# A change to a kernel

A Trainium2 kernel in raw Bass. Each change is traced through the code before it is run; then its result is given, and at the end why.

## The inputs

From the reference program:

~~~python
kernel_name = 'mk_gnn_preln_d1_gnn_r64_26ff06'
~~~

The reference program's inputs, by name, type and shape:

~~~text
x: float32 [100000, 64]
src: int32 [25000]
dst: int32 [25000]
edge_attr_4: float32 [25000, 4]
L0_gnn_deg_hist: float32 [11]
L0_gnn_weight: float32 [1, 64, 64]
L0_gnn_W_e: float32 [3, 64]
L0_gnn_b_e: float32 [64]
L0_gnn_W_pre: float32 [192, 64]
L0_gnn_b_pre: float32 [64]
L0_gnn_W_post: float32 [832, 64]
L0_gnn_b_post: float32 [64]
L0_gnn_W_ih: float32 [192, 64]
L0_gnn_W_hh: float32 [192, 64]
L0_gnn_b_ih: float32 [192]
L0_gnn_b_hh: float32 [192]
~~~

## The kernel

This version passes the check below. Parts that the changes do not touch are left out, as marked.

~~~python
import concourse.bass as bass
from concourse import mybir
from contextlib import ExitStack
NODES, C, EDGES = 100000, 64, 25000
P = 128
BLOCKS = 25
GROUPS = 32
ROWS = P * GROUPS
STRIDE = (NODES - ROWS) // (BLOCKS - 1)
CHUNKS = 4
GC = GROUPS // CHUNKS
TILES = 8
EB = P * TILES
HALF = EB // 2
TH = TILES // 2
ALL_TILES = BLOCKS * TILES
EDGES_PADDED = BLOCKS * EB
RC = EDGES_PADDED // P
OUT_OF_RANGE = 1 << 20
BIG = 1.5e38
EPS = 1e-5
# ... lines 22 to 28 stand in the diff
        self.j, self.off = j, off
    def times(self, per, plus=0):
        c = per * self.off + plus
        return c if self.j is None else self.j * (2 * per) + c
    def pair(self, per):
        c = per * (self.off // 2 + 1)
        return c if self.j is None else self.j * per + c
    def next(self, n=1):
        return At(self.j, self.off + n)
    @property
    def par(self):
        return self.off % 2
def wait(e, sem, value):
    if isinstance(value, int) and value <= 0:
        return
    e.wait_ge(sem, value)
def gnn_kernel(nc, x, gidx, key_l, next_l, key_r, prev_r, key_b, attr_r, ew_l, ident, w_t, w_pre, w_post,
               wih_t, whh_t, we_t, b_pre, b_post, bih_c, bhh_c, bih_r, bhh_r, deg_hist, out):
    f32, bf16, i32 = mybir.dt.float32, mybir.dt.bfloat16, mybir.dt.int32
    ALU, ACT, AX = mybir.AluOpType, mybir.ActivationFunctionType, mybir.AxisListType.X
    ctx = ExitStack()
    with ctx:
        def sb(name, shape, dt=f32):
            return ctx.enter_context(nc.sbuf_tensor(name, shape, dt))
        def pb(name, shape):
            return ctx.enter_context(nc.psum_tensor(name, shape, f32))
        def sem(name):
# ... lines 56 to 63 left out
        GIDX = sb("GIDX", [P, ALL_TILES * 2], i32)
        SIDX = sb("SIDX", [P, ALL_TILES], i32)
        COEFS = sb("COEFS", [P, ALL_TILES, 4])
# ... lines 67 to 78 left out
        X = [sb(f"X{i}", [P, GROUPS, C]) for i in range(2)]
        XN = [sb(f"XN{i}", [P, GROUPS, C]) for i in range(2)]
        SQ = sb("SQ", [P, GROUPS, C])
# ... lines 82 to 89 left out
        SUM = sb("SUM", [P, GROUPS + 2 * TILES])
        MEAN = sb("MEAN", [P, GROUPS + 2 * TILES])
        SSQ = sb("SSQ", [P, GROUPS + 2 * TILES])
        VAR = sb("VAR", [P, GROUPS + 2 * TILES])
        RSTD = sb("RSTD", [P, GROUPS + 2 * TILES])
        IX = [sb(f"IX{i}", [P, 2 * TILES], i32) for i in range(2)]
# ... lines 96 to 102 stand in the diff
        COEF = [sb(f"COEF{i}", [P, TILES, 4]) for i in range(2)]
        VTS = sb("VTS", [P, EB])
        H = sb("H", [P, HALF])
        CAP = sb("CAP", [P, HALF])
        S = sb("S", [P, EB])
        MX = [sb(f"MX{i}", [P, EB]) for i in range(2)]
        MS = sb("MS", [P, TILES, 2 * C])
        M2 = sb("M2", [P, TILES, C])
        MST = sb("MST", [P, EB])
        T1 = sb("T1", [P, TH, 2 * C])
        OS = sb("OS", [P, TH, C])
        HOT = sb("HOT", [P, EB])
        RZ = sb("RZ", [P, TILES, 2 * C])
        TG = sb("TG", [P, TH, C])
        UG = sb("UG", [P, TILES, C])
        NG = sb("NG", [P, TILES, C])
        DG = sb("DG", [P, TILES, C])
        RES = [sb(f"RES{i}", [P, TILES, C]) for i in range(2)]
        SIX = [sb(f"SIX{i}", [P, TILES], i32) for i in range(2)]
# ... lines 122 to 179 left out
        ILG = sb("ILG", [P, ALL_TILES])
        NOEDGE = sb("NOEDGE", [P, 8])
        M1D = sb("M1D", [C, 2, C])
        names = """setup_loaded ident_loaded zeroed flags_made iota_made logs_ready split_saved split_loaded
# ... lines 184 to 193 stand in the diff
        def rows(t, start):
            return t[bass.ds(start, ROWS), :].rearrange("(p g) c -> p g c", p=P)
        loads = [
            (KR[:, :], key_r), (PR[:, :], prev_r), (AR_IN[:, :, :], attr_r), (KL[:, :], key_l), (NL[:, :], next_l),
            (KB, key_b), (GIDX[:, :], gidx), (EW[:, :], ew_l), (DH[:, :], deg_hist.partition_broadcast(P)),
# ... lines 199 to 207 left out
        for k in range(3):
            base = C + 4 * C * k
            cols = slice(C * k, C * k + C)
            loads += [(OW1[0:C, cols], w_post[base:base + C, :]), (OW1[C:P, cols], w_post[base + 3 * C:base + 4 * C, :]),
                      (OW2[0:C, cols], w_post[base + 2 * C:base + 3 * C, :]), (OW2[C:P, cols], w_post[base + C:base + 2 * C, :]),
# ... lines 213 to 218 stand in the diff
            for to, of in loads:
                sp.dma_start(to, of).then_inc(q["setup_loaded"], 16)
            sp.dma_start(X[0][:, :, :], rows(x, 0)).then_inc(x_loaded[0], 16)
# ... lines 222 to 231 left out
            sp.wait_ge(q["late_made"], 1)
            sp.dma_start(late_cell, LATEI[:, :]).then_inc(q["late_saved"], 16)
            sp.wait_ge(q["late_saved"], 16)
            sp.dma_start(LATE[0:1, 0:BLOCKS], late_cell.rearrange("b a -> a b")).then_inc(q["late_loaded"], 16)
# ... lines 236 to 242 left out
            for j in range(PARTS):
                for i in range(PARTS):
                    at = (j * PARTS + i) * AR
                    sp.dma_start(WAUG[at:at + AR, 0:C], wau_rows[:, j, :]).then_inc(q["split_loaded"], 16)
# ... lines 247 to 253 left out
            def load_attributes(b):
                start = b.times(EB)
                start = start if isinstance(start, int) else sp.snap(start)
                wait(sp, q["qk_done"], b.next(-1).times(2))
# ... lines 258 to 263 left out
            def step(i, more=True):
                here = i.times(STRIDE)
                here = here if isinstance(here, int) else sp.snap(here)
                if i.j is not None or i.off > 0:
                    sp.wait_ge(stored[1 - i.par], i.next(-1).pair(16))
                    sp.sem_inc(q["blocks_final"], 1)
                if more:
                    then = i.next().times(STRIDE)
                    then = then if isinstance(then, int) else sp.snap(then)
                    sp.dma_start(X[1 - i.par][:, :, :], rows(x, then)).then_inc(x_loaded[1 - i.par], 16)
                    load_attributes(i.next())
                sp.wait_ge(q["out_done"], i.times(CHUNKS, CHUNKS))
                sp.dma_start(rows(out, here), X[i.par][:, :, :]).then_inc(stored[i.par], 16)
            step(At(None, 0))
            step(At(None, 1))
            with sp.Fori(0, (BLOCKS - 3) // 2) as j:
                step(At(j, 2))
                step(At(j, 3))
            step(At(None, BLOCKS - 1), more=False)
            sp.wait_ge(stored[0], At(None, BLOCKS - 1).pair(16))
            sp.sem_inc(q["blocks_final"], 1)
        @block.gpsimd
        def _(pool):
# ... lines 287 to 303 left out
                      allow_small_or_imprecise_dtypes=True).then_inc(q["iota_made"], 1)
            pool.wait_ge(q["setup_loaded"], SETUP_LOADS)
            pool.wait_ge(q["tables_ready"], 1)
# ... lines 307 to 340 stand in the diff
                    pool.indirect_dma_start(
                        out, bass.IndirectOffsetOnAxis(index[:, t:t + 1], 0), results[:, t, :], None,
                        bounds_check=bound, oob_is_err=False).then_inc(done, 16)
            def send(b):
                number = b.times(1)
                number = number if isinstance(number, int) else pool.snap(number)
                with pool.If(any_late > 0):
                    for t in range(TILES):
                        pool.dma_start(parked[bass.ds(number, 1), :, C * t:C * t + C].rearrange("a p c -> p (a c)"),
# ... lines 350 to 368 stand in the diff
                with pool.Fori(0, BLOCKS) as b:
                    at = pool.snap(b * TILES)
                    pool.tensor_copy(SIX[0][:, :], SIDX[:, bass.ds(at, TILES)]).then_inc(q["park_index"], 1)
# ... lines 372 to 383 stand in the diff
        def _(dve):
            done = [0]
            base = [At(None, 0), 0]
# ... lines 387 to 389 left out
            def settle():
                dve.wait_ge(q["chain"], base[0].times(PER_STEP, base[1] + done[0]))
            def link(ins):
                chained(ins)
                settle()
            tt, ts, stt, copy = dve.tensor_tensor, dve.tensor_scalar, dve.scalar_tensor_tensor, dve.tensor_copy
            dve.wait_ge(q["setup_loaded"], SETUP_LOADS)
            dve.wait_ge(q["iota_made"], 1)
            copy(W2[:, :], KR[:, :])
            link(copy(LOC[:, :], PR[:, :]))
            link(tt(W2[:, :], W2[:, :], LOC[:, :], ALU.is_equal))
            copy(KEEP[:, :], W2[:, :]).then_inc(q["flags_made"], 1)
            ew_r = AR_IN[:, 3, :]
            for k in range(3):
                tt(AE[:, k, :], AR_IN[:, k, :], ew_r, ALU.mult)
            copy(AE[:, 3, :], ew_r)
            link(dve.memset(AE[:, 4, :], 1.0))
            for i in range(PARTS):
                link(copy(APART[:, i, :, :], AE[:, :, :]))
                if i < PARTS - 1:
                    link(tt(AE[:, :, :], AE[:, :, :], APART[:, i, :, :], ALU.subtract))
            dve.sem_inc(q["flags_made"], 1)
# ... lines 412 to 414 left out
            copy(LAST[:, :], LOC[:, RC - 1:RC]).then_inc(q["prep_ready"], 1)
# ... lines 416 to 418 left out
            dve.sem_inc(q["prep_ready"], 1)
# ... lines 420 to 422 left out
            ts(CNT_R[:, :], W2[:, :], -1.0, 1.0, ALU.mult, ALU.add).then_inc(q["flags_made"], 1)
# ... lines 424 to 431 left out
            copy(LATEI[:, :], LATEC[:, 2:3]).then_inc(q["late_made"], 1)
            dve.wait_ge(q["late_loaded"], 16)
            dve.tensor_reduce(LATE[:, BLOCKS:BLOCKS + 1], LATE[:, 0:BLOCKS - 3], AX, ALU.max).then_inc(q["any_late"], 1)
# ... lines 435 to 459 left out
            dve.sem_inc(q["prep_ready"], 1)
# ... lines 461 to 464 left out
            dve.sem_inc(q["flags_made"], 1)
# ... lines 466 to 469 left out
            dve.sem_inc(q["flags_made"], 1)
            dve.wait_ge(q["prep"], 4)
            link(tt(BV[:, :], TOUT[0:C, 0:1], BPC[:, :], ALU.add))
            dve.sem_inc(q["prep_ready"], 1)
            for g in range(2):
                for h in range(2):
                    r = slice(C * h, C * h + C)
                    tt(DW[r, g, r], TIN[r, C * g:C * g + C], WHH2[r, C * g:C * g + C], ALU.add)
                copy(SW[C:P, C * g:C * g + C], WIH2[C:P, C * g:C * g + C])
                tt(SW[0:C, C * g:C * g + C], TIN[0:C, C * g:C * g + C], WHH2[0:C, C * g:C * g + C], ALU.add)
            for h in range(2):
                r = slice(C * h, C * h + C)
                copy(DW[r, 2, r], WHH2[r, 2 * C:3 * C])
                copy(DW[r, 3, r], TIN[r, 2 * C:3 * C])
            copy(SW[0:C, 2 * C:3 * C], WHH2[0:C, 2 * C:3 * C])
            copy(SW[0:C, 3 * C:4 * C], TIN[0:C, 2 * C:3 * C])
            link(copy(SW[C:P, 3 * C:4 * C], WIH2[C:P, 2 * C:3 * C]))
            dve.wait_ge(q["prep"], 5)
            tt(DB[:, 0:2], EP[:, 0:2], BIC[:, 0:2], ALU.add)
            copy(DB[:, 2:3], BHC[:, 2:3])
            link(tt(DB[:, 3:4], EP[:, 2:3], BIC[:, 2:3], ALU.add))
            dve.wait_ge(q["split_loaded"], 16 * 11)
            link(copy(WAUG[:, C:P], WAUG[:, 0:C]))
            link(ts(WAUG[:, C:P], WAUG[:, 0:C], -1.0, None, ALU.mult))
            dve.wait_ge(q["prep"], 6)
            copy(W0[:, 0:RC // 2], GATE[:, 0, 0:RC // 2])
            link(copy(W0[:, RC // 2:RC], GATE[:, 0, P:P + RC // 2]))
            dve.sem_inc(q["prep_ready"], 1)
            copy(COEFS[:, :, 3], EW[:, :])
            dve.reciprocal(COEFS[:, :, 0], W0[:, :])
            dve.wait_ge(q["logs_ready"], 2)
            dve.reciprocal(ILG[:, :], LG[:, :])
            link(ts(COEFS[:, :, 1], LG[:, :], IAVG[:, 0:1], None, ALU.mult))
# ... lines 503 to 547 stand in the diff
                link(stt(T[:, :], GATE[:, 2, :], DB[:, 2:3], SR[c % 2][:, :], ALU.add, ALU.mult))
                dve.wait_ge(q["gates_done"], i.times(4 * CHUNKS, 4 * c + 4))
                wait(dve, q["tanh_d"], i.times(CHUNKS, c - 1))
                tt(U[c % 2][:, :], T[:, :], GATE[:, 3, :], ALU.add).then_inc(q["t_u"], 1)
            def mix(i, c):
                dve.wait_ge(q["tanh_d"], i.times(CHUNKS, c + 1))
                link(tt(D[:, :], HT[c % 2][:, :], NN[c % 2][:, :], ALU.subtract))
                dve.wait_ge(q["sig_z"], i.times(CHUNKS, c + 1))
                link(tt(D[:, :], D[:, :], SZ[c % 2][:, :], ALU.mult))
                wait(dve, q["to_done"], i.times(CHUNKS, c - 1))
                tt(Y[c % 2][:, :], D[:, :], NN[c % 2][:, :], ALU.add).then_inc(q["y_ready"], 1)
            def add_x(i, c):
                dve.wait_ge(q["to_done"], i.times(CHUNKS, c + 1))
                xs = X[i.par][:, GC * c:GC * c + GC, :].rearrange("p g c -> p (g c)")
                tt(xs, xs, TOUT[:, :], ALU.add).then_inc(q["out_done"], 1)
            def scan(i, h):
                cols = slice(HALF * h, HALF * h + HALF)
                dve.wait_ge(q["qk_evac"], i.times(2, h + 1))
                wait(dve, q["st_done"], i.times(1))
                wait(dve, q["o_done"], i.next(-1).times(2))
                first = h == 0 and i.j is None and i.off == 0
# ... lines 569 to 571 left out
                dve.tensor_tensor_scan(S[:, cols], EP[:, HALF:EB], H[:, :], s0, ALU.mult, ALU.add)
                dve.tensor_tensor_scan(MX[i.par][:, cols], CAP[:, :], EP[:, 0:HALF], m0, ALU.min, ALU.max)\
                    .then_inc(q["scan_done"], 1)
            def moments(i):
                dve.wait_ge(q["st_done"], i.times(1, 1))
                wait(dve, q["t2_done"], i.times(1))
                tt(MS[:, :, :], EPT, spread(COEF[i.par][:, :, 0], P), ALU.mult).then_inc(q["ms_read"], 1)
                dve.wait_ge(q["ms_read"], i.times(1, 1))
                link(tt(M2[:, :, :], MS[:, :, 0:C], MS[:, :, 0:C], ALU.mult))
                link(tt(MS[:, :, C:P], MS[:, :, C:P], M2[:, :, :], ALU.subtract))
                ts(MS[:, :, C:P], MS[:, :, C:P], 0.0, EPS, ALU.max, ALU.add).then_inc(q["v_ready"], 1)
            def post(b, h):
                tiles = slice(TH * h, TH * h + TH)
                dve.wait_ge(q["o_done"], b.times(2, h + 1))
                t1 = T1[:, :, :].rearrange("p t (k c) -> p t k c", k=2)
                scalers = spread(COEF[b.par][:, tiles, 1:3], C)
                link(tt(t1, EPW[:, :, C:3 * C].rearrange("p t (k c) -> p t k c", k=2), scalers, ALU.mult))
                link(tt(OS[:, :, :], T1[:, :, 0:C], T1[:, :, C:P], ALU.add))
                tt(HO[b.par][:, tiles, C:P], OS[:, :, :], EPW[:, :, 0:C], ALU.add).then_inc(q["od_done"], 1)
            def edge_gate_n(b, h):
                tiles = slice(TH * h, TH * h + TH)
                dve.wait_ge(q["sig_g"], b.times(2, h + 1))
                link(tt(TG[:, :, :], EPW[:, :, 2 * C:3 * C], RZ[:, tiles, 0:C], ALU.mult))
# ... lines 595 to 616 stand in the diff
                gate_n(i, 2)
# ... lines 618 to 642 stand in the diff
            base[:] = [At(None, 1), at_one - PER_STEP]
            step(At(None, 1))
            assert done[0] == PER_STEP, done[0]
            with dve.Fori(0, (BLOCKS - 3) // 2) as j:
                for k in range(2):
                    base[0] = At(j, 2 + k)
                    step(At(j, 2 + k))
            base[0] = At(None, BLOCKS - 1)
            step(At(None, BLOCKS - 1), new=False)
            last = At(None, BLOCKS - 1)
# ... lines 653 to 658 left out
        def _(act):
            def act_on(out_, in_, func, **kw):
                return act.activation(out_, in_, func, **kw)
            act.wait_ge(q["setup_loaded"], SETUP_LOADS)
            act.wait_ge(q["zeroed"], 1)
            act_on(LDH[:, :], DH[:, :], ACT.Ln, bias=ONE[:, 0:1])
            act_on(NOEDGE[:, 3:4], ONE[:, :], ACT.Ln, bias=ONE[:, 0:1]).then_inc(q["logs_ready"], 1)
# ... lines 666 to 677 stand in the diff
                    act_on(MS[:, :, C:P], MS[:, :, C:P], ACT.Sqrt).then_inc(q["std_ready"], 1)
                if new:
                    b = i.next()
                    act.wait_ge(q["var_ready"], b.times(1, 1))
                    act_on(VAR[:, :], VAR[:, :], ACT.Sqrt).then_inc(q["sd_ready"], 1)
            def take_h(i, c):
                act.wait_ge(q["td_done"], i.times(CHUNKS, c + 1))
                wait(act, q["gates_done"], i.times(4 * CHUNKS, 4 * (c - 1)))
                wait(act, q["y_ready"], i.times(CHUNKS, c - 1))
                act_on(HT[c % 2][:, :], TIN[:, :], ACT.Relu).then_inc(q["td_copied"], 1)
            def gates_rz(i, c):
                act.wait_ge(q["gates_done"], i.times(4 * CHUNKS, 4 * c + 1))
                wait(act, q["t_u"], i.times(CHUNKS, c - 1))
                act_on(SR[c % 2][:, :], GATE[:, 0, :], ACT.Sigmoid, bias=DB[:, 0:1]).then_inc(q["sig_r"], 1)
                act.wait_ge(q["gates_done"], i.times(4 * CHUNKS, 4 * c + 2))
                wait(act, q["y_ready"], i.times(CHUNKS, c - 1))
                act_on(SZ[c % 2][:, :], GATE[:, 1, :], ACT.Sigmoid, bias=DB[:, 1:2]).then_inc(q["sig_z"], 1)
            def gate_n(i, c):
                act.wait_ge(q["t_u"], i.times(CHUNKS, c + 1))
                wait(act, q["y_ready"], i.times(CHUNKS, c - 1))
                act_on(NN[c % 2][:, :], U[c % 2][:, :], ACT.Tanh, bias=DB[:, 3:4]).then_inc(q["tanh_d"], 1)
            def messages(i, h):
                act.wait_ge(q["qk_done"], i.times(2, h + 1))
                wait(act, q["scan_done"], i.times(2, h))
                act_on(H[0:C, :], EP[0:C, 0:HALF], ACT.Copy)
                act_on(H[C:P, :], EP[C:P, 0:HALF], ACT.Square)
                act_on(CAP[:, :], EP[:, HALF:EB], ACT.Copy, scale=2 * BIG, bias=-BIG).then_inc(q["qk_evac"], 1)
# ... lines 705 to 711 stand in the diff
                act.wait_ge(q["gru_u"], b.times(2, h + 1))
                act_on(NG[:, tiles, :], UG[:, tiles, :], ACT.Tanh).then_inc(q["tanh_g"], 1)
            def take_v(i):
                act.wait_ge(q["vt_done"], i.times(1, 1))
                wait(act, q["qk_done"], i.times(2))
                act_on(VTS[:, :], EP[:, :], ACT.Copy).then_inc(q["vt_copied"], 1)
            def take_moments(b):
                act.wait_ge(q["t2_done"], b.times(1, 1))
                wait(act, q["o_done"], b.times(2))
                act_on(MST[:, :], EP[:, :], ACT.Copy).then_inc(q["t2_copied"], 1)
            def take_ho(b):
# ... lines 723 to 735 stand in the diff
                gates_rz(i, 1)
                take_h(i, 2)
                messages(i, 1)
# ... lines 739 to 760 stand in the diff
                step(At(j, 2))
# ... lines 762 to 768 stand in the diff
                edge_gate_n(last, h)
        @block.tensor
        def _(pe):
# ... lines 772 to 793 left out
            pe.wait_ge(q["cnt_loaded"], 16)
            half = RC // 2
            tr(GATE[:, 0, 0:half], CNT_T[:, 0, :], ID[0:half, 0:half])
# ... lines 797 to 803 stand in the diff
                    last = tr(TIN[:, P * k:P * k + P], XN[i.par][:, g:g + 2, :].rearrange("p g c -> p (g c)"), ID[:, :])
                last.then_inc(q["td_done"], 1)
            def gates(i, c):
                pe.wait_ge(q["td_copied"], i.times(CHUNKS, c + 1))
                for g, free in enumerate((q["sig_r"], q["sig_z"], q["t_u"], q["t_u"])):
                    wait(pe, free, i.times(CHUNKS, c))
                    mm(GATE[:, g, :], DW[:, g, :], HT[c % 2][:, :], start=True, stop=True).then_inc(q["gates_done"], 1)
            def rows_out(i, c):
                pe.wait_ge(q["y_ready"], i.times(CHUNKS, c + 1))
                wait(pe, q["out_done"], i.times(CHUNKS, c))
                for k in range(4):
                    last = tr(TOUT[:, P * k:P * k + P], Y[c % 2][:, P * k:P * k + P], ID[:, :])
                last.then_inc(q["to_done"], 1)
            def tiles_turned(of, done_):
# ... lines 818 to 834 stand in the diff
                    pe.wait_ge(q["scan_done"], i.times(2, 1))
                cols = slice(HALF * h, HALF * h + HALF)
                att = ATT[i.par][:, cols]
# ... lines 838 to 840 left out
            def post(b, h, scans):
                pe.wait_ge(q["t2_copied"], b.times(1, 1))
                if scans is not None:
                    pe.wait_ge(q["scan_done"], scans.times(2, h + 1))
                elif h:
                    pe.wait_ge(q["od_done"], b.times(2, 1))
                for t in range(TH):
# ... lines 848 to 850 left out
                last.then_inc(q["o_done"], 1)
            def turn_sums(i):
                wait(pe, q["od_done"], i.times(2))
                pe.wait_ge(q["scan_done"], i.times(2, 2))
                for t in range(TILES):
                    last = tr(EPT[:, t, :], S[:, P * t:P * t + P], ID[:, :])
                last.then_inc(q["st_done"], 1)
# ... lines 858 to 863 stand in the diff
                pe.wait_ge(q["t3_copied"], b.times(1, 1))
                if h:
                    pe.wait_ge(q["gru_u"], b.times(2, 1))
                for a in range(2):
                    mm(EP[:, HALF * a:HALF * a + HALF], ONESB[:, :], SBIAS[:, :, :].rearrange("p a c -> p (a c)"),
                       start=True, stop=False, skip_group_check=True)
                    for t in (2 * a, 2 * a + 1):
# ... lines 871 to 893 stand in the diff
                turn_sums(i)
# ... lines 895 to 915 stand in the diff
            edge_gates(last, 0)
            edge_gates(last, 1)
def kernel(x, src, dst, edge_attr_4, L0_gnn_deg_hist, L0_gnn_weight, L0_gnn_W_e, L0_gnn_b_e, L0_gnn_W_pre, L0_gnn_b_pre,
# ... lines 919 to 924 left out
    def padded(a, value):
        return np.concatenate([a, np.full((pad,) + a.shape[1:], value, a.dtype)])
# ... lines 927 to 929 left out
    ends = np.full(1, NODES, dst.dtype), np.full(1, -1, dst.dtype)
# ... lines 931 to 934 left out
    arrays = {
        "x": x, "gidx": gidx, "key_l": by_tile(key), "next_l": by_tile(np.concatenate([key[1:], ends[0]])),
        "key_r": key.reshape(P, RC), "prev_r": np.concatenate([ends[1], key[:-1]]).reshape(P, RC),
        "key_b": key.reshape(BLOCKS, EB), "attr_r": attr.T.reshape(4, P, RC).transpose(1, 0, 2),
# ... lines 939 to 954 left out
~~~

## The check

Each version is built for the chip and then run in the instruction-level simulator with its race detector on. The run must end, and the outputs must be finite and agree with the reference within bounds. A version can fail by a data race, a semaphore race, a deadlock, NaN or inf, wrong values, a read of memory that it has not written, or a refusal by the build. The simulator fills memory that was never written with NaN and refuses most reads of bytes that still belong to an earlier tile. The race detector takes semaphore waits and drains, with what follows from them, as order. Queue order serves between TensorE's matmuls and transposes, except in the row-tile case below; on another engine it does not order a compute instruction's write after an earlier compute instruction's read, whatever the distance. It also counts as data races, when nothing orders them, two engines on one PSUM bank and 32-partition quadrant, reads included; two matmuls from different row tiles of one tiling mode into one bank and quadrant; and two Pool instructions in which different Q7 cores both read or both write the same 16 partitions, the cores being counted from each operand's start partition. A wait on an engine's compute instruction covers its earlier compute instructions. Most reads of SBUF or PSUM bytes last written under another tensor's name are refused, padding included.

## Change 1, to the kernel above

~~~diff
--- before.py
+++ after.py
@@ -22,7 +22,7 @@
 PARTS = 3
 AR = 5
 KEEP_ROW = PARTS * PARTS * AR
-PER_STEP = 31
+PER_STEP = 28
 assert STRIDE * (BLOCKS - 1) + ROWS == NODES and EDGES <= EDGES_PADDED
 class At:
     def __init__(self, j, off):
@@ -96,7 +96,7 @@
         XG = [sb(f"XG{i}", [P, TILES, 2, C]) for i in range(2)]
         EC = sb("EC", [P, TILES, 2, C])
         ESQ = sb("ESQ", [P, TILES * 2, C])
-        HS = sb("HS", [P, TILES, C])
+        RW = sb("RW", [P, TILES, 2])
         V = sb("V", [P, TILES, 2 * C])
         HO = [sb(f"HO{i}", [P, TILES, 2 * C]) for i in range(2)]
         XD = [sb(f"XD{i}", [P, TILES, C]) for i in range(2)]
@@ -184,10 +184,10 @@
             prep prep_ready cnt_saved cnt_loaded chain chain_act tables_ready
             x_loaded0 x_loaded1 stored0 stored1 blocks_final att_loaded0 att_loaded1
             td_done td_copied gates_done sig_r sig_z t_u tanh_d y_ready to_done out_done
-            xc_ready ec_ready squares var_ready sd_ready norm_done xg_used
+            means_ready xc_ready ec_ready squares var_ready sd_ready xn_done norm_done h_kept xd_kept
             vt_done vt_copied qk_done qk_evac scan_done st_done ms_read v_ready std_ready
-            t2_done t2_copied o_done od_done t3_done t3_copied g_done sig_g gru_u tanh_g res_done
-            gathered0 gathered1 scattered0 scattered1 late_made late_saved late_loaded any_late park_loaded park_index park_done index_copied index_seen""".split()
+            t2_done t2_copied o_done od_done t3_done t3_copied g_done sig_g gru_u tanh_g mix_done res_done
+            gathered0 gathered1 scattered0 scattered1 late_made late_saved late_loaded any_late park_loaded park_index park_done gather_index scatter_index count_seen""".split()
         q = {n: sem(n) for n in names}
         x_loaded, stored, att_loaded, gathered, scattered = (
             [q[n + "0"], q[n + "1"]] for n in ("x_loaded", "stored", "att_loaded", "gathered", "scattered"))
@@ -213,6 +213,10 @@
                       (STDW[:, k, :], w_post[base + 3 * C:base + 4 * C, :])]
         SETUP_LOADS = 16 * len(loads)
         block = ctx.enter_context(nc.Block())
+        def spread(ap, n):
+            return ap.unsqueeze(len(ap.shape)).to_broadcast(list(ap.shape) + [n])
+        E0 = GROUPS
+        E1 = GROUPS + 2 * TILES
         @block.sync
         def _(sp):
             sp.dma_start(ID[:, :], ident).then_inc(q["ident_loaded"], 16)
@@ -307,34 +311,55 @@
             pool.wait_ge(q["any_late"], 1)
             bound = pool.to_reg(NODES - 1)
             any_late = pool.value_load(LATE[0:1, BLOCKS:BLOCKS + 1], min_val=0, max_val=1)
-            def gather(b):
-                at = b.times(2 * TILES)
-                at = at if isinstance(at, int) else pool.snap(at)
-                wait(pool, q["xg_used"], b.next(-1).times(1))
-                pool.tensor_copy(IX[b.par][:, :], GIDX[:, bass.ds(at, 2 * TILES)]).then_inc(q["index_copied"], 1)
-                wait(pool, q["index_copied"], copies(b, 0))
-                pool.sem_inc(q["index_seen"], 1)
-                for t in range(TILES):
+            def seen(sem, count):
+                wait(pool, sem, count)
+                pool.sem_inc(q["count_seen"], 1)
+            def gather(b, part):
+                if part == 0:
+                    at = b.times(2 * TILES)
+                    at = at if isinstance(at, int) else pool.snap(at)
+                    pool.tensor_copy(IX[b.par][:, :], GIDX[:, bass.ds(at, 2 * TILES)]).then_inc(q["gather_index"], 1)
+                    if b.j is not None or b.off > 1:
+                        keep_x(b.next(-2))
+                        seen(q["xd_kept"], b.times(1, -1))
+                    seen(q["gather_index"], b.times(1, 1))
+                for t in range(TH * part, TH * part + TH):
                     for w in range(2):
                         pool.indirect_dma_start(
                             XG[b.par][:, t, w, :], None, x,
                             bass.IndirectOffsetOnAxis(IX[b.par][:, 2 * t + w:2 * t + w + 1], 0),
                             bounds_check=bound, oob_is_err=False).then_inc(gathered[b.par], 16)
-            def copies(b, scatter):
-                if scatter:
-                    return b.times(2, 4)
-                if b.j is None and b.off < 3:
-                    return b.off + 1
-                return b.times(2, -2)
+            def keep_x(b):
+                pool.tensor_copy(XD[b.par][:, :, :], XG[b.par][:, :, 0, :]).then_inc(q["xd_kept"], 1)
+            def centre_edges(b):
+                seen(q["means_ready"], b.times(2, 1))
+                wait_h = b.times(1)
+                if not (isinstance(wait_h, int) and wait_h <= 0):
+                    seen(q["h_kept"], wait_h)
+                pool.tensor_tensor(EC[:, :, :, :].rearrange("p t w c -> p (t w) c"),
+                                   XG[b.par][:, :, :, :].rearrange("p t w c -> p (t w) c"),
+                                   spread(MEAN[:, E0:E1], C), ALU.subtract).then_inc(q["ec_ready"], 1)
+            def centre_rows(b):
+                seen(q["means_ready"], b.times(2, 2))
+                wait_td = b.next(-1).times(CHUNKS)
+                if not (isinstance(wait_td, int) and wait_td <= 0):
+                    seen(q["td_done"], wait_td)
+                pool.tensor_tensor(XN[b.par][:, :, :], X[b.par][:, :, :], spread(MEAN[:, 0:E0], C), ALU.subtract)\
+                    .then_inc(q["xc_ready"], 1)
+            def finish(b):
+                if b.j is not None or b.off > 1:
+                    seen(scattered[b.par], b.next(-2).pair(16 * TILES))
+                seen(q["xd_kept"], b.times(1, 1))
+                seen(q["mix_done"], b.times(1, 1))
+                pool.tensor_tensor(RES[b.par][:, :, :], DG[:, :, :], XD[b.par][:, :, :], ALU.add)\
+                    .then_inc(q["res_done"], 1)
             def scatter(b, last=False):
                 at = b.times(TILES)
                 at = at if isinstance(at, int) else pool.snap(at)
-                wait(pool, scattered[b.par], b.next(-2).pair(16 * TILES))
-                pool.wait_ge(q["res_done"], b.times(1, 1))
-                pool.wait_ge(q["blocks_final"], BLOCKS if last else b.times(1, 2))
-                pool.tensor_copy(SIX[b.par][:, :], SIDX[:, bass.ds(at, TILES)]).then_inc(q["index_copied"], 1)
-                wait(pool, q["index_copied"], b.times(2, 5) if not last else b.off + BLOCKS + 1)
-                pool.sem_inc(q["index_seen"], 1)
+                pool.tensor_copy(SIX[b.par][:, :], SIDX[:, bass.ds(at, TILES)]).then_inc(q["scatter_index"], 1)
+                seen(q["res_done"], b.times(1, 1))
+                seen(q["scatter_index"], b.times(1, 1))
+                seen(q["blocks_final"], BLOCKS if last else b.times(1, 2))
                 send(b)
             def rows_to_out(index, results, done):
                 for t in range(TILES):
@@ -350,19 +375,39 @@
                                        RES[b.par][:, t, :]).then_inc(scattered[b.par], 16)
                 with pool.Else():
                     rows_to_out(SIX[b.par], RES[b.par], scattered[b.par])
-            gather(At(None, 0))
-            gather(At(None, 1))
-            gather(At(None, 2))
-            for k in range(2):
-                gather(At(None, 3 + k))
-                scatter(At(None, k))
+            def step(i, rows=True, more=True, ends=True):
+                if ends:
+                    finish(i.next(-2))
+                    scatter(i.next(-2))
+                if more:
+                    gather(i.next(2), 0)
+                else:
+                    keep_x(i)
+                if rows:
+                    centre_edges(i.next())
+                    centre_rows(i.next())
+                if more:
+                    gather(i.next(2), 1)
+            for b in range(2):
+                for part in range(2):
+                    gather(At(None, b), part)
+                if b == 0:
+                    centre_edges(At(None, 0))
+                    centre_rows(At(None, 0))
+            step(At(None, 0), ends=False)
+            step(At(None, 1), ends=False)
             with pool.Fori(0, (BLOCKS - 5) // 2) as j:
-                for k in range(2):
-                    gather(At(j, 5 + k))
-                    scatter(At(j, 2 + k))
-            scatter(At(None, BLOCKS - 3), last=True)
-            scatter(At(None, BLOCKS - 2), last=True)
-            scatter(At(None, BLOCKS - 1), last=True)
+                step(At(j, 2))
+                step(At(j, 3))
+            step(At(None, BLOCKS - 3))
+            step(At(None, BLOCKS - 2), more=False)
+            finish(At(None, BLOCKS - 3))
+            keep_x(At(None, BLOCKS - 1))
+            finish(At(None, BLOCKS - 2))
+            for b in range(BLOCKS - 3, BLOCKS):
+                if b == BLOCKS - 1:
+                    finish(At(None, b))
+                scatter(At(None, b), last=True)
             for par in range(2):
                 pool.wait_ge(scattered[par], 16 * TILES * ((BLOCKS + 1 - par) // 2))
             with pool.If(any_late > 0):
@@ -372,12 +417,12 @@
                     pool.dma_start(RES[0][:, :, :].rearrange("p t c -> p (t c)"),
                                    parked[bass.ds(b, 1), :, :].rearrange("a p c -> p (a c)")).then_inc(q["park_loaded"], 16)
                     pool.wait_ge(q["park_index"], b + 1)
-                    pool.sem_inc(q["index_seen"], 1)
+                    pool.sem_inc(q["count_seen"], 1)
                     pool.wait_ge(q["park_loaded"], b * 16 + 16)
-                    pool.sem_inc(q["index_seen"], 1)
+                    pool.sem_inc(q["count_seen"], 1)
                     rows_to_out(SIX[0], RES[0], q["park_done"])
                     pool.wait_ge(q["park_done"], b * (16 * TILES) + 16 * TILES)
-                    pool.sem_inc(q["index_seen"], 1)
+                    pool.sem_inc(q["count_seen"], 1)
             with pool.Else():
                 pool.nop()
         @block.vector
@@ -503,45 +548,39 @@
             link(ts(ILG[:, :], ILG[:, :], AVG[:, 0:1], None, ALU.mult))
             link(tt(COEFS[:, :, 2], ILG[:, :], COEFS[:, :, 1], ALU.mult))
             dve.sem_inc(q["tables_ready"], 1)
-            def spread(ap, n):
-                return ap.unsqueeze(len(ap.shape)).to_broadcast(list(ap.shape) + [n])
-            E0 = GROUPS
-            E1 = GROUPS + 2 * TILES
-            def centre(b):
-                dve.wait_ge(x_loaded[b.par], b.pair(16))
-                link(dve.tensor_reduce(SUM[:, 0:E0], X[b.par][:, :, :], AX, ALU.add))
-                link(ts(MEAN[:, 0:E0], SUM[:, 0:E0], 1.0 / C, None, ALU.mult))
-                wait(dve, q["td_done"], b.next(-1).times(CHUNKS))
-                tt(XN[b.par][:, :, :], X[b.par][:, :, :], spread(MEAN[:, 0:E0], C), ALU.subtract)\
-                    .then_inc(q["xc_ready"], 1)
+            def edge_means(b):
                 dve.wait_ge(gathered[b.par], b.pair(16 * 2 * TILES))
                 xg = XG[b.par][:, :, :, :].rearrange("p t w c -> p (t w) c")
                 link(dve.tensor_reduce(SUM[:, E0:E1], xg, AX, ALU.add))
-                link(ts(MEAN[:, E0:E1], SUM[:, E0:E1], 1.0 / C, None, ALU.mult))
-                tt(EC[:, :, :, :].rearrange("p t w c -> p (t w) c"), xg, spread(MEAN[:, E0:E1], C), ALU.subtract)\
-                    .then_inc(q["ec_ready"], 1)
+                ts(MEAN[:, E0:E1], SUM[:, E0:E1], 1.0 / C, None, ALU.mult).then_inc(q["means_ready"], 1)
+            def row_means(b):
+                dve.wait_ge(x_loaded[b.par], b.pair(16))
+                link(dve.tensor_reduce(SUM[:, 0:E0], X[b.par][:, :, :], AX, ALU.add))
+                ts(MEAN[:, 0:E0], SUM[:, 0:E0], 1.0 / C, None, ALU.mult).then_inc(q["means_ready"], 1)
             def variance(b):
                 dve.wait_ge(q["squares"], b.times(2, 1))
-                dve.tensor_reduce(SSQ[:, 0:E0], SQ[:, :, :], AX, ALU.add)
+                dve.tensor_reduce(SSQ[:, E0:E1], ESQ[:, :, :], AX, ALU.add)
                 dve.wait_ge(q["squares"], b.times(2, 2))
-                link(dve.tensor_reduce(SSQ[:, E0:E1], ESQ[:, :, :], AX, ALU.add))
-                wait(dve, q["norm_done"], b.times(1))
+                link(dve.tensor_reduce(SSQ[:, 0:E0], SQ[:, :, :], AX, ALU.add))
+                wait(dve, q["xn_done"], b.times(1))
                 ts(VAR[:, :], SSQ[:, :], 1.0 / C, EPS, ALU.mult, ALU.add).then_inc(q["var_ready"], 1)
             def normalise(b):
                 dve.wait_ge(q["sd_ready"], b.times(1, 1))
                 link(dve.reciprocal(RSTD[:, :], VAR[:, :]))
-                link(tt(XN[b.par][:, :, :], XN[b.par][:, :, :], spread(RSTD[:, 0:E0], C), ALU.mult))
+                tt(XN[b.par][:, :, :], XN[b.par][:, :, :], spread(RSTD[:, 0:E0], C), ALU.mult).then_inc(q["xn_done"], 1)
+            def weighted(b):
                 at = b.times(TILES)
                 at = at if isinstance(at, int) else dve.snap(at)
-                ts(COEF[b.par][:, :, :], COEFS[:, bass.ds(at, TILES), :], 1.0, None, ALU.mult)
+                link(ts(COEF[b.par][:, :, :], COEFS[:, bass.ds(at, TILES), :], 1.0, None, ALU.mult))
                 rs = RSTD[:, E0:E1].rearrange("p (t w) -> p t w", w=2)
-                stt(HO[b.par][:, :, 0:C], EC[:, :, 0, :], 0.0, spread(rs[:, :, 0], C), ALU.max, ALU.mult)
-                link(stt(HS[:, :, :], EC[:, :, 1, :], 0.0, spread(rs[:, :, 1], C), ALU.max, ALU.mult))
-                copy(XD[b.par][:, :, :], XG[b.par][:, :, 0, :]).then_inc(q["xg_used"], 1)
+                link(tt(RW[:, :, :], rs, spread(COEF[b.par][:, :, 3], 2), ALU.mult))
                 wait(dve, q["vt_done"], b.times(1))
-                ew = spread(COEF[b.par][:, :, 3], C)
-                tt(V[:, :, 0:C], HO[b.par][:, :, 0:C], ew, ALU.mult)
-                tt(V[:, :, C:P], HS[:, :, :], ew, ALU.mult).then_inc(q["norm_done"], 1)
+                stt(V[:, :, :].rearrange("p t (w c) -> p t w c", w=2), EC[:, :, :, :], 0.0, spread(RW[:, :, :], C),
+                    ALU.max, ALU.mult).then_inc(q["norm_done"], 1)
+            def keep_h(b):
+                stt(HO[b.par][:, :, 0:C], EC[:, :, 0, :], 0.0,
+                    spread(RSTD[:, E0:E1].rearrange("p (t w) -> p t w", w=2)[:, :, 0], C), ALU.max, ALU.mult)\
+                    .then_inc(q["h_kept"], 1)
             def gate_n(i, c):
                 dve.wait_ge(q["sig_r"], i.times(CHUNKS, c + 1))
                 dve.wait_ge(q["gates_done"], i.times(4 * CHUNKS, 4 * c + 3))
@@ -595,22 +634,25 @@
                 tt(UG[:, tiles, :], TG[:, :, :], EPW[:, :, 3 * C:4 * C], ALU.add).then_inc(q["gru_u"], 1)
             def edge_mix(b):
                 dve.wait_ge(q["tanh_g"], b.times(2, 2))
-                wait(dve, scattered[b.par], b.next(-2).pair(16 * TILES)) if b.j is not None or b.off > 1 else None
+                wait(dve, q["res_done"], b.times(1))
                 link(tt(DG[:, :, :], HO[b.par][:, :, 0:C], NG[:, :, :], ALU.subtract))
                 link(tt(DG[:, :, :], DG[:, :, :], RZ[:, :, C:P], ALU.mult))
-                link(tt(DG[:, :, :], DG[:, :, :], NG[:, :, :], ALU.add))
-                tt(RES[b.par][:, :, :], DG[:, :, :], XD[b.par][:, :, :], ALU.add).then_inc(q["res_done"], 1)
+                tt(DG[:, :, :], DG[:, :, :], NG[:, :, :], ALU.add).then_inc(q["mix_done"], 1)
             def step(i, new=True, old=True):
                 p = i.next(-1)
                 done[0] = 0
                 gate_n(i, 0)
                 scan(i, 0)
                 mix(i, 0)
+                if new:
+                    edge_means(i.next())
                 if old:
                     post(p, 0)
                 gate_n(i, 1)
                 add_x(i, 0)
                 scan(i, 1)
+                if new:
+                    row_means(i.next())
                 mix(i, 1)
                 if old:
                     post(p, 1)
@@ -618,25 +660,29 @@
                 add_x(i, 1)
                 moments(i)
                 mix(i, 2)
-                if new:
-                    centre(i.next())
                 gate_n(i, 3)
                 add_x(i, 2)
                 if old:
                     edge_gate_n(p, 0)
-                mix(i, 3)
+                if new:
+                    variance(i.next())
                 if old:
                     edge_gate_n(p, 1)
+                mix(i, 3)
                 if new:
-                    variance(i.next())
+                    normalise(i.next())
+                    weighted(i.next())
                 add_x(i, 3)
                 if old:
                     edge_mix(p)
                 if new:
-                    normalise(i.next())
-            centre(At(None, 0))
+                    keep_h(i.next())
+            edge_means(At(None, 0))
+            row_means(At(None, 0))
             variance(At(None, 0))
             normalise(At(None, 0))
+            weighted(At(None, 0))
+            keep_h(At(None, 0))
             base[1] = done[0]
             step(At(None, 0), old=False)
             at_one = base[1] + done[0]
@@ -666,12 +712,12 @@
             act.wait_ge(q["prep_ready"], 5)
             act_on(LG[:, :], W0[:, :], ACT.Ln, bias=ONE[:, 0:1]).then_inc(q["logs_ready"], 1)
             def squares(b):
-                act.wait_ge(q["xc_ready"], b.times(1, 1))
+                act.wait_ge(q["ec_ready"], b.times(1, 1))
                 wait(act, q["var_ready"], b.times(1))
-                act_on(SQ[:, :, :], XN[b.par][:, :, :], ACT.Square).then_inc(q["squares"], 1)
-                act.wait_ge(q["ec_ready"], b.times(1, 1))
                 act_on(ESQ[:, :, :], EC[:, :, :, :].rearrange("p t w c -> p (t w) c"), ACT.Square)\
                     .then_inc(q["squares"], 1)
+                act.wait_ge(q["xc_ready"], b.times(1, 1))
+                act_on(SQ[:, :, :], XN[b.par][:, :, :], ACT.Square).then_inc(q["squares"], 1)
             def roots(i, new=True, cur=True):
                 if cur:
                     act.wait_ge(q["v_ready"], i.times(1, 1))
@@ -705,7 +751,7 @@
             def edge_gates_rz(b, h):
                 tiles = slice(TH * h, TH * h + TH)
                 act.wait_ge(q["g_done"], b.times(2, h + 1))
-                wait(act, q["res_done"], b.times(1))
+                wait(act, q["mix_done"], b.times(1))
                 act_on(RZ[:, tiles, :], EPW[:, :, 0:2 * C], ACT.Sigmoid).then_inc(q["sig_g"], 1)
             def edge_gate_n(b, h):
                 tiles = slice(TH * h, TH * h + TH)
@@ -723,13 +769,12 @@
                 act.wait_ge(q["t3_done"], b.times(1, 1))
                 wait(act, q["g_done"], b.times(2))
                 act_on(HOT[:, :], EP[:, :], ACT.Copy).then_inc(q["t3_copied"], 1)
+            def start(i):
+                take_h(i, 0)
+                take_v(i)
+                gates_rz(i, 0)
             def step(i, new=True, old=True):
                 p = i.next(-1)
-                take_h(i, 0)
-                take_v(i)
-                if old:
-                    take_moments(p)
-                gates_rz(i, 0)
                 take_h(i, 1)
                 messages(i, 0)
                 gate_n(i, 0)
@@ -739,22 +784,25 @@
                 gate_n(i, 1)
                 gates_rz(i, 2)
                 take_h(i, 3)
-                if old:
-                    take_ho(p)
                 gate_n(i, 2)
                 if new:
                     squares(i.next())
                 gates_rz(i, 3)
                 if old:
-                    edge_gates_rz(p, 0)
+                    take_ho(p)
                 gate_n(i, 3)
                 if old:
+                    edge_gates_rz(p, 0)
                     edge_gate_n(p, 0)
                     edge_gates_rz(p, 1)
                     edge_gate_n(p, 1)
                 roots(i, new)
+                take_moments(i)
+                if new:
+                    start(i.next())
             squares(At(None, 0))
             roots(At(None, -1), cur=False)
+            start(At(None, 0))
             step(At(None, 0), old=False)
             step(At(None, 1))
             with act.Fori(0, (BLOCKS - 3) // 2) as j:
@@ -762,7 +810,6 @@
                 step(At(j, 3))
             last = At(None, BLOCKS - 1)
             step(last, new=False)
-            take_moments(last)
             take_ho(last)
             for h in range(2):
                 edge_gates_rz(last, h)
@@ -797,7 +844,7 @@
             tr(GATE[:, 0, P:P + half], CNT_T[:, 1, :], ID[0:half, 0:half]).then_inc(q["prep"], 1)
             pe.wait_ge(q["tables_ready"], 1)
             def rows_in(i, c):
-                pe.wait_ge(q["norm_done"], i.times(1, 1))
+                pe.wait_ge(q["xn_done"], i.times(1, 1))
                 wait(pe, q["td_copied"], i.times(CHUNKS, c))
                 for k in range(4):
                     g = GC * c + 2 * k
@@ -818,17 +865,17 @@
                 for t in range(TILES):
                     last = tr(EPT[:, t, :], of[:, t, :], ID[:, :])
                 last.then_inc(done_, 1)
+            def turn_moments(i):
+                wait(pe, q["gru_u"], i.times(2))
+                pe.wait_ge(q["std_ready"], i.times(1, 1))
+                tiles_turned(MS, q["t2_done"])
             def turn_v(i):
-                wait(pe, q["gru_u"], i.next(-1).times(2))
+                pe.wait_ge(q["norm_done"], i.times(1, 1))
+                wait(pe, q["t2_copied"], i.times(1))
                 tiles_turned(V, q["vt_done"])
-            def turn_moments(b):
-                pe.wait_ge(q["vt_copied"], b.times(1, 2) if b.j is not None or b.off < BLOCKS - 1 else BLOCKS)
-                pe.wait_ge(q["std_ready"], b.times(1, 1))
-                tiles_turned(MS, q["t2_done"])
             def messages(i, h):
                 if h == 0:
                     pe.wait_ge(q["vt_copied"], i.times(1, 1))
-                    wait(pe, q["t2_copied"], i.times(1))
                     pe.wait_ge(att_loaded[i.par], i.pair(16 * (PARTS + 1)))
                 else:
                     wait(pe, q["od_done"], i.next(-1).times(2, 1))
@@ -858,6 +905,7 @@
             def turn_ho(b, sums):
                 if sums is not None:
                     pe.wait_ge(q["ms_read"], sums.times(1, 1))
+                pe.wait_ge(q["h_kept"], b.times(1, 1))
                 pe.wait_ge(q["od_done"], b.times(2, 2))
                 tiles_turned(HO[b.par], q["t3_done"])
             def edge_gates(b, h):
@@ -871,23 +919,22 @@
                         cols = slice(HALF * h + P * t, HALF * h + P * t + P)
                         last = mm(EPW[:, t, :], HOT[:, cols], SW[:, :], start=False, stop=t % 2 == 1, skip_group_check=True)
                 last.then_inc(q["g_done"], 1)
-            def step(i, old=True):
-                p = i.next(-1)
+            def start(i):
                 rows_in(i, 0)
                 turn_v(i)
-                if old:
-                    turn_moments(p)
+                gates(i, 0)
+            def step(i, new=True, old=True):
+                p = i.next(-1)
                 rows_in(i, 1)
-                gates(i, 0)
                 messages(i, 0)
+                gates(i, 1)
                 rows_in(i, 2)
-                gates(i, 1)
                 if old:
                     post(p, 0, i)
                 rows_out(i, 0)
                 messages(i, 1)
+                gates(i, 2)
                 rows_in(i, 3)
-                gates(i, 2)
                 if old:
                     post(p, 1, i)
                 rows_out(i, 1)
@@ -895,21 +942,22 @@
                 gates(i, 3)
                 if old:
                     turn_ho(p, i)
+                    edge_gates(p, 0)
                 rows_out(i, 2)
                 if old:
-                    edge_gates(p, 0)
                     edge_gates(p, 1)
                 rows_out(i, 3)
+                turn_moments(i)
+                if new:
+                    start(i.next())
+            start(At(None, 0))
             step(At(None, 0), old=False)
             step(At(None, 1))
             with pe.Fori(0, (BLOCKS - 3) // 2) as j:
                 step(At(j, 2))
                 step(At(j, 3))
             last = At(None, BLOCKS - 1)
-            step(last)
-            pe.wait_ge(q["ms_read"], BLOCKS)
-            pe.wait_ge(q["gru_u"], 2 * (BLOCKS - 1))
-            turn_moments(last)
+            step(last, new=False)
             post(last, 0, None)
             post(last, 1, None)
             turn_ho(last, None)
~~~

### Trace

1. Hunks in order.
- `PER_STEP` 31 to 28 (`chain`).
- `HS` replaced by `RW` [P,8,2].
- Semaphores: new `means_ready xn_done h_kept xd_kept mix_done gather_index scatter_index count_seen`; `xg_used index_copied index_seen` gone.
- `spread`, `E0`, `E1` moved up.
- Pool: `gather` split in halves; new `keep_x` (XD from XG), `centre_edges` (EC), `centre_rows` (XN), `finish` (RES); `scatter` rewired.
- Pool step order rebuilt; rename in the park loop.
- DVE: `centre` becomes `edge_means`, `row_means`; `normalise` splits into `normalise`, `weighted`, `keep_h`; `edge_mix` ends on `mix_done`; step reordered.
- ACT: `squares` swapped; RZ waits on `mix_done`; `start()` and `take_moments(i)` close the step.
- PE: `rows_in` waits on `xn_done`; `turn_moments`, `turn_v` rewired; `turn_ho` waits on `h_kept`; step reordered.

2. Link count. Gone: four in `centre`, the XN and HS links in `normalise`, one in `edge_mix`: 7. New: `edge_means` 1, `row_means` 1, `weighted` 2: 4. 31−7+4 = 28, equal to the constant.

3. Operands. Pool's new compute touches only SBUF (XG, XD, EC, XN, X, MEAN, DG, RES), all from partition 0 over 128 partitions, so each Q7 core keeps its own 16. The new `stt` into V has three free dims on all operands (EC is [P,8,2,64]). The old `stt` calls had two. Whether this form allows three, the Trainium skill does not say; it stays open.

4. Pool's XD and XG. Prologue: gather(0), centre(0), gather(1). step(0): gather(2,0) copies IX[0], runs `keep_x(0)`, waits `xd_kept` ≥ 1, then overwrites XG[0]. Earlier readers of XG[0]: `edge_means(0)` on DVE, covered by `means_ready` ≥ 1 in `centre_edges(0)`; `centre_edges(0)` on Pool, earlier than `keep_x(0)`, so the `xd_kept` wait covers it. `keep_x(0)` reads XG[0] after gathered[0], inherited through `means_ready`. For step(5): gather(7) waits `xd_kept` ≥ 6, the sixth copy, `keep_x(5)`. IX[0] rewrite against the DMAs of gather(0): their completion reaches Pool through gathered, then `means_ready`. These hold.

5. XD overwrite. step(2): `finish(0)` reads XD[0] and increments `res_done`; `scatter(0)` does `seen(q["res_done"], 1)`; then `keep_x(2)` writes XD[0]. Closed in the loop and at steps 22, 23: step(23) runs finish(21), scatter(21), `keep_x(23)` into XD[1].

6. The tail: `finish(At(None, BLOCKS - 3))` is finish(22), which reads XD[0]; the next Pool instruction is `keep_x(At(None, BLOCKS - 1))`, `keep_x(24)`, par 0, which writes XD[0]:
`pool.tensor_tensor(RES[b.par], DG, XD[b.par], ALU.add).then_inc(q["res_done"], 1)` followed by `pool.tensor_copy(XD[b.par], XG[b.par][:, :, 0, :])`.
Does anything stand between them? `keep_x` contains no wait. `finish` ends on the instruction itself, and no `scatter(22)` follows, since the scatters are deferred to the final loop. The check states that queue order off TensorE does not order a compute instruction's write after an earlier compute instruction's read. So the write of XD[0] by `keep_x(24)` is unordered against the read in finish(22): a data race on every schedule that reaches the tail. Its read of XG[0] is covered, since `centre_edges(24)` in step(23) saw `means_ready` ≥ 49.

7. Does the run reach the tail? Step i on Pool: finish(i−2) needs `mix_done` ≥ i−1, given by `edge_mix(i-2)` in DVE step i−1. `centre_edges(i+1)` needs `edge_means(i+1)` in DVE step i, which needs gather(i+1) part 1, issued in Pool step i−1. `h_kept` ≥ i+1 comes from `keep_h(i)` at the end of DVE step i−1. `centre_rows(i+1)` needs `td_done` ≥ 4i, from block i−1. scatter(i−2) needs `blocks_final` ≥ i, which SP gives at its step i after stored(i−1), after `add_x(i-1,3)`. DVE `edge_mix(b)` waits `res_done` ≥ b, finish(b−1), in Pool step b+1, which needs only DVE step b. In the tail `edge_mix(23)` needs finish(22), and `edge_mix(24)` needs finish(23): both come before the scatters that wait for `blocks_final` = 25. `xd_kept` ≥ 24 and ≥ 25 are supplied by `keep_x(23)`, `keep_x(24)`. No cycle here.

8. PE, ACT, DVE cycle test in step i. PE `edge_gates(p,0)` needs `t3_copied`; ACT `take_ho(p)` follows `gates_rz(i,3)` and needs only `turn_ho`. ACT `gate_n(i,3)` needs DVE `gate_n(i,3)`, whose predecessor `mix(i,2)` needs ACT `gate_n(i,2)`, earlier. DVE `add_x(i,2)` needs `rows_out(i,2)`, behind `edge_gates(p,0)`, which is free of it. ACT `squares(i+1)` needs Pool's centring, hence `row_means(i+1)`, which sits after `scan(i,1)` and needs only earlier ACT work, and Pool's finish and scatter of i−2, which rest on step i−1. DVE `variance(i+1)` precedes `edge_gate_n(p,1)` and needs `squares`, early. ACT `roots` needs `v_ready`, `var_ready`; `take_moments(i)` needs `turn_moments(i)`, after `rows_out(i,3)`, which needs `mix(i,3)` and `add_x(i,2)`. `normalise(i+1)` needs only `roots`. The chain runs through.

9. Other moved accesses.
- MEAN edge half rewritten by `edge_means(b+1)` against `centre_edges(b)`: `ec_ready` → `squares` → `variance(b)` on DVE, earlier. The row half is covered alike through `xc_ready`.
- `add_x(i,0)` writes X after Pool's read, ordered by the same chain.
- EC rewrite by `centre_edges(b)`: `h_kept` ≥ b covers `weighted`, `keep_h` and, through `variance`, ACT's read.
- `keep_h(i+1)` writes HO[par] after `edge_mix(i-1)` reads it, only two instructions back. The first read of HO in `edge_mix` is linked, so it has completed.
- RSTD rewrite in `normalise(b+1)` against `keep_h(b)`: later links on DVE cover it.
- DG rewrite waits on `res_done`; RES rewrite waits on `scattered`. finish(24) waits scattered[0] ≥ pair for 22, issued by scatter(22) just before.
- NG rewrite against the last line of `edge_mix`: ACT waited `mix_done` in `edge_gates_rz`.
- SIX rewrite: `finish` saw scattered in the loop; for scatter(22), (23), finish(22), (23) did so.
- EP: `turn_moments(i)` waits `gru_u` ≥ 2i; at i = 0 it relies on `std_ready`, which follows `ms_read` through `v_ready`. `turn_v` waits `t2_copied`. `messages(i,0)` waits `vt_copied`.

10. Semaphore races. gathered[par] for b+2 begins only after Pool has seen `means_ready` for b, so DVE's wait for b has passed. `means_ready` has one incrementing engine in fixed order. Lines 258 to 263 and the DVE tail, 653 to 658, are left out.

11. Weighing. The count, the liveness and the steady-state buffers close. The three-dim `stt` is an open possibility of refusal at build, unsupported by any printed rule. The certain fault is step 6: `keep_x(24)` writes XD[0] straight after finish(22) reads it, on Pool, with no wait. The forecast is a data race reported in the tail.

Verdict before the run: it fails with a data race (chance of passing: 7 in 100).

### Result

The version failed with a data race.

~~~text
RaceCondition: Single-core race (core 0)
WRITE(XD0) without proper synchronization with prior op READ(XD0) which is Pool instruction #739, but this WRITE is only synchronized with Pool instructions through #738.
Prior Instruction I-745 :  PL TensorTensor out=[dt.float32@RES0_set:[[512, 128], [1, 512]]] in=[dt.float32@DG_set:[[512, 128], [1, 512]], dt.float32@XD0_set:[[512, 128], [1, 512]]] op=AluOpType.add  update:S[res_done]++1
Current Instruction I-746 :  PL TensorCopy out=[dt.float32@XD0_set:[[512, 128], [1, 512]]] in=[dt.float32@XG0_set:[[1024, 128], [128, 8], [1, 64]]]  update:S[xd_kept]++1
~~~

## Trying a fix

Step 6 found this fault. I-745, Pool #739, is finish(22) reading XD0; I-746 is `keep_x(24)` overwriting it, synchronized only through #738. A repair must wait for `res_done` ≥ 23, the count that finish(22) completes, before the copy; finish(23) comes later.

~~~diff
--- before.py
+++ after.py
@@ -403,4 +403,5 @@
             step(At(None, BLOCKS - 2), more=False)
             finish(At(None, BLOCKS - 3))
+            seen(q["res_done"], BLOCKS - 2)
             keep_x(At(None, BLOCKS - 1))
             finish(At(None, BLOCKS - 2))
~~~

The wait orders the copy after the read by finish(22). `BLOCKS - 2` is 23, reached when finish(22) completes; that rests on `mix_done` ≥ 23 from `edge_mix(22)`, not on anything later on Pool, so no cycle arises. The increment of finish(23) follows the wait, so the count does not race. The remaining risk is a second fault in the last block, where the left-out DVE tail runs. Chance of passing: 85 in 100.

The patched version passed the check.

The pass confirms the missing order as the fault. It was not run on a chip. The wait cures it. "A repair must wait for `res_done` ≥ 23" is too strong: `keep_x(24)` placed after finish(23) would be ordered too, because that call waits for `mix_done` ≥ 24, and `edge_mix(23)` on DVE first waits for `res_done` ≥ 23.

## Why change 1 failed

The deciding rule is the check's: off TensorE, queue order does not order a compute instruction's write after an earlier compute instruction's read. In the kernel before the change both accesses ran on DVE, with `link` waits between them.

Harm on a chip is not settled. The Trainium skill ("GPSIMD Engine Reference") warns of a Pool instruction reading partitions that a different core wrote in the preceding one; here each core keeps its own 16.

The trace in hindsight. Step 6 decided it, and step 5 correctly showed what closes the same pair in the steady steps. Step 9 holds two small slips, neither of which changes its conclusions: the read of HO in `edge_mix` is three instructions before `keep_h`, not two, and `scatter(23)` stands between `scatter(22)` and `finish(24)`. The open doubt of step 3, the `stt` with three free dims into V, is settled for the build: the version ran to the tail, and the patched version keeps that line and passes. That pass also supports the link count of 28 in step 2 and the liveness of steps 7 and 8, in the simulator only. Step 10 declared the left-out lines, 258 to 263 and the DVE tail, and the verdict did not rest on them.

To carry over. When a hand-written tail reorders the helpers of a double-buffered loop, check that a wait or a drain, directly or through what follows from it, orders each rewrite of a parity buffer after its earlier reads, since the wait may have lived in a helper (here `scatter`) that the tail defers.
